# Splitting the late parameter loads into three groups, moving them to the SP queue, and placing their waits nearer first use

A Trainium2 kernel in raw Bass, reviewed for correctness before it was run.

## The reference

~~~python
import numpy as np
import jax
import jax.numpy as jnp
def _softmax(x, axis=-1):
    return jax.nn.softmax(x, axis=axis)
def _gelu(x):
    return jax.nn.gelu(x, approximate=True)
def _silu(x):
    return jax.nn.silu(x)
def _sigmoid(x):
    return jax.nn.sigmoid(x)
def _layernorm(x, axis=-1, eps=1e-05):
    m = jnp.mean(x, axis=axis, keepdims=True)
    v = jnp.var(x, axis=axis, keepdims=True)
    return (x - m) / jnp.sqrt(v + eps)
def _scatter_add(tgt, idx, src, axis=0):
    return tgt.at[idx].add(src)
def _segment_sum(src, seg, n):
    return jax.ops.segment_sum(src, seg, n)
kernel_name = 'mk_xattn_seq_d2_seqx_r8_fb2a8a'
def setup_inputs(seed: int=0):
    np.random.seed(seed)
    _w = jnp.asarray
    def _rec_inputs():
        import jax
        import jax.numpy as jnp
        _rk = jax.random.key(seed)
        x = 7.22e-05 + 1 * jax.random.normal(jax.random.fold_in(_rk, 1), (128, 64, 128), jnp.float32)
        _lenS = 64 - jax.random.randint(jax.random.fold_in(_rk, 7), (128,), 0, max(1, 64 // 4) + 1, jnp.int32)
        _lenS2 = 64 - jax.random.randint(jax.random.fold_in(_rk, 8), (128,), 0, max(1, 64 // 4) + 1, jnp.int32)
        _ctx_1024P = jax.random.normal(jax.random.fold_in(_rk, 11), (128, 16, 128), jnp.float32)
        _ctx_1024c = jax.random.dirichlet(jax.random.fold_in(_rk, 511), 0.3 * jnp.ones((16,), jnp.float32), (128, 64))
        _ctx_1024t = jnp.einsum('bsk,bkd->bsd', _ctx_1024c, _ctx_1024P)
        _ctx_1024t = _ctx_1024t * jax.lax.rsqrt(jnp.mean(jnp.square(_ctx_1024t)) + 1e-12) * 0.953939
        ctx_1024 = 4.13588e-05 + 0.999923 * (_ctx_1024t + 0.3 * jax.random.normal(jax.random.fold_in(_rk, 611), (128, 64, 128), jnp.float32))
        _validS = jnp.arange(64)[None, :] < _lenS[:, None]
        _validS2 = jnp.arange(64)[None, :] < _lenS2[:, None]
        _causal = jnp.tril(jnp.ones((64, 64), dtype=bool))
        mask_BxS2_ik0 = jnp.where(jnp.broadcast_to(_validS2[:, :], (128, 64)), 0, 1).astype(jnp.int32)
        return (x, ctx_1024, mask_BxS2_ik0)
    x, ctx_1024, mask_BxS2_ik0 = _rec_inputs()
    def _L0_xattn_setup():
        import jax, jax.numpy as jnp
        import numpy as np
        H = 16
        EPS = 1e-05
        key = jax.random.key(seed)
        ks = jax.random.split(key, 12)
        B, S, D = (4, 256, 128)
        sc = 1.0 / np.sqrt(D)
        return {'queries': jax.random.normal(ks[0], (B, S, D), jnp.float32), 'keys': jax.random.normal(ks[1], (B, S, D), jnp.float32), 'values': jax.random.normal(ks[2], (B, S, D), jnp.float32), 'attention_mask': jax.random.randint(ks[3], (B, S), 0, 2, jnp.int32), 'Wq': jax.random.normal(ks[4], (D, D), jnp.float32) * sc, 'bq': jnp.zeros((D,), jnp.float32), 'Wk': jax.random.normal(ks[5], (D, D), jnp.float32) * sc, 'bk': jnp.zeros((D,), jnp.float32), 'Wv': jax.random.normal(ks[6], (D, D), jnp.float32) * sc, 'bv': jnp.zeros((D,), jnp.float32), 'gamma': jnp.ones((D,), jnp.float32), 'beta': jnp.zeros((D,), jnp.float32)}
    _L0_xattn_all = _L0_xattn_setup()
    _L0_xattn_in = {k: v for k, v in _L0_xattn_all.items() if k in ('Wq', 'bq', 'Wk', 'bk', 'Wv', 'bv', 'gamma', 'beta')}
    del _L0_xattn_all
    def _L1_xattn_setup():
        import jax, jax.numpy as jnp
        import numpy as np
        import math
        D_MODEL = 128
        NUM_HEADS = 16
        D_FF = 512
        EPS = 1e-05
        def _linear_params(key, fan_in, fan_out):
            k1, k2 = jax.random.split(key)
            bound = 1.0 / math.sqrt(fan_in)
            W = jax.random.uniform(k1, (fan_in, fan_out), jnp.float32, -bound, bound)
            b = jax.random.uniform(k2, (fan_out,), jnp.float32, -bound, bound)
            return (W, b)
        def _layernorm(x, g, b):
            mu = jnp.mean(x, axis=-1, keepdims=True)
            var = jnp.mean((x - mu) ** 2, axis=-1, keepdims=True)
            return (x - mu) * jax.lax.rsqrt(var + EPS) * g + b
        def _mha(q_in, kv_in, wq, bq, wk, bk, wv, bv, wo, bo):
            B, Sq, D = q_in.shape
            Skv = kv_in.shape[1]
            H, dk = (NUM_HEADS, D // NUM_HEADS)
            Q = (q_in @ wq + bq).reshape(B, Sq, H, dk).transpose(0, 2, 1, 3)
            K = (kv_in @ wk + bk).reshape(B, Skv, H, dk).transpose(0, 2, 1, 3)
            V = (kv_in @ wv + bv).reshape(B, Skv, H, dk).transpose(0, 2, 1, 3)
            scores = jnp.einsum('bhqd,bhkd->bhqk', Q, K) / math.sqrt(dk)
            probs = jax.nn.softmax(scores, axis=-1)
            attn = jnp.einsum('bhqk,bhkd->bhqd', probs, V)
            attn = attn.transpose(0, 2, 1, 3).reshape(B, Sq, D)
            return attn @ wo + bo
        key = jax.random.key(seed)
        keys = jax.random.split(key, 16)
        src = jax.random.normal(keys[0], (4, 256, D_MODEL), jnp.float32)
        tgt = jax.random.normal(keys[1], (4, 256, D_MODEL), jnp.float32)
        sa_wq, sa_bq = _linear_params(keys[2], D_MODEL, D_MODEL)
        sa_wk, sa_bk = _linear_params(keys[3], D_MODEL, D_MODEL)
        sa_wv, sa_bv = _linear_params(keys[4], D_MODEL, D_MODEL)
        sa_wo, sa_bo = _linear_params(keys[5], D_MODEL, D_MODEL)
        ca_wq, ca_bq = _linear_params(keys[6], D_MODEL, D_MODEL)
        ca_wk, ca_bk = _linear_params(keys[7], D_MODEL, D_MODEL)
        ca_wv, ca_bv = _linear_params(keys[8], D_MODEL, D_MODEL)
        ca_wo, ca_bo = _linear_params(keys[9], D_MODEL, D_MODEL)
        ff_w1, ff_b1 = _linear_params(keys[10], D_MODEL, D_FF)
        ff_w2, ff_b2 = _linear_params(keys[11], D_FF, D_MODEL)
        ones = jnp.ones((D_MODEL,), jnp.float32)
        zeros = jnp.zeros((D_MODEL,), jnp.float32)
        return dict(src=src, tgt=tgt, sa_wq=sa_wq, sa_bq=sa_bq, sa_wk=sa_wk, sa_bk=sa_bk, sa_wv=sa_wv, sa_bv=sa_bv, sa_wo=sa_wo, sa_bo=sa_bo, ca_wq=ca_wq, ca_bq=ca_bq, ca_wk=ca_wk, ca_bk=ca_bk, ca_wv=ca_wv, ca_bv=ca_bv, ca_wo=ca_wo, ca_bo=ca_bo, ff_w1=ff_w1, ff_b1=ff_b1, ff_w2=ff_w2, ff_b2=ff_b2, ln1_g=ones, ln1_b=zeros, ln2_g=ones, ln2_b=zeros, ln3_g=ones, ln3_b=zeros)
    _L1_xattn_all = _L1_xattn_setup()
    _L1_xattn_in = {k: v for k, v in _L1_xattn_all.items() if k in ('sa_wq', 'sa_bq', 'sa_wk', 'sa_bk', 'sa_wv', 'sa_bv', 'sa_wo', 'sa_bo', 'ca_wq', 'ca_bq', 'ca_wk', 'ca_bk', 'ca_wv', 'ca_bv', 'ca_wo', 'ca_bo', 'ff_w1', 'ff_b1', 'ff_w2', 'ff_b2', 'ln1_g', 'ln1_b', 'ln2_g', 'ln2_b', 'ln3_g', 'ln3_b')}
    del _L1_xattn_all
    return {'x': x, 'ctx_1024': ctx_1024, 'mask_BxS2_ik0': mask_BxS2_ik0, 'L0_xattn_Wq': _L0_xattn_in['Wq'], 'L0_xattn_bq': _L0_xattn_in['bq'], 'L0_xattn_Wk': _L0_xattn_in['Wk'], 'L0_xattn_bk': _L0_xattn_in['bk'], 'L0_xattn_Wv': _L0_xattn_in['Wv'], 'L0_xattn_bv': _L0_xattn_in['bv'], 'L0_xattn_gamma': _L0_xattn_in['gamma'], 'L0_xattn_beta': _L0_xattn_in['beta'], 'L1_xattn_sa_wq': _L1_xattn_in['sa_wq'], 'L1_xattn_sa_bq': _L1_xattn_in['sa_bq'], 'L1_xattn_sa_wk': _L1_xattn_in['sa_wk'], 'L1_xattn_sa_bk': _L1_xattn_in['sa_bk'], 'L1_xattn_sa_wv': _L1_xattn_in['sa_wv'], 'L1_xattn_sa_bv': _L1_xattn_in['sa_bv'], 'L1_xattn_sa_wo': _L1_xattn_in['sa_wo'], 'L1_xattn_sa_bo': _L1_xattn_in['sa_bo'], 'L1_xattn_ca_wq': _L1_xattn_in['ca_wq'], 'L1_xattn_ca_bq': _L1_xattn_in['ca_bq'], 'L1_xattn_ca_wk': _L1_xattn_in['ca_wk'], 'L1_xattn_ca_bk': _L1_xattn_in['ca_bk'], 'L1_xattn_ca_wv': _L1_xattn_in['ca_wv'], 'L1_xattn_ca_bv': _L1_xattn_in['ca_bv'], 'L1_xattn_ca_wo': _L1_xattn_in['ca_wo'], 'L1_xattn_ca_bo': _L1_xattn_in['ca_bo'], 'L1_xattn_ff_w1': _L1_xattn_in['ff_w1'], 'L1_xattn_ff_b1': _L1_xattn_in['ff_b1'], 'L1_xattn_ff_w2': _L1_xattn_in['ff_w2'], 'L1_xattn_ff_b2': _L1_xattn_in['ff_b2'], 'L1_xattn_ln1_g': _L1_xattn_in['ln1_g'], 'L1_xattn_ln1_b': _L1_xattn_in['ln1_b'], 'L1_xattn_ln2_g': _L1_xattn_in['ln2_g'], 'L1_xattn_ln2_b': _L1_xattn_in['ln2_b'], 'L1_xattn_ln3_g': _L1_xattn_in['ln3_g'], 'L1_xattn_ln3_b': _L1_xattn_in['ln3_b']}
def reference(x, ctx_1024, mask_BxS2_ik0, L0_xattn_Wq, L0_xattn_bq, L0_xattn_Wk, L0_xattn_bk, L0_xattn_Wv, L0_xattn_bv, L0_xattn_gamma, L0_xattn_beta, L1_xattn_sa_wq, L1_xattn_sa_bq, L1_xattn_sa_wk, L1_xattn_sa_bk, L1_xattn_sa_wv, L1_xattn_sa_bv, L1_xattn_sa_wo, L1_xattn_sa_bo, L1_xattn_ca_wq, L1_xattn_ca_bq, L1_xattn_ca_wk, L1_xattn_ca_bk, L1_xattn_ca_wv, L1_xattn_ca_bv, L1_xattn_ca_wo, L1_xattn_ca_bo, L1_xattn_ff_w1, L1_xattn_ff_b1, L1_xattn_ff_w2, L1_xattn_ff_b2, L1_xattn_ln1_g, L1_xattn_ln1_b, L1_xattn_ln2_g, L1_xattn_ln2_b, L1_xattn_ln3_g, L1_xattn_ln3_b):
    import jax
    import jax.numpy as jnp
    def _L0_xattn_ref(queries, keys, values, attention_mask, Wq, bq, Wk, bk, Wv, bv, gamma, beta):
        import jax, jax.numpy as jnp
        import numpy as np
        H = 16
        EPS = 1e-05
        B, S, D = queries.shape
        dh = D // H
        q = jax.nn.relu(jnp.einsum('bsd,de->bse', queries, Wq) + bq)
        k = jax.nn.relu(jnp.einsum('bsd,de->bse', keys, Wk) + bk)
        v = jax.nn.relu(jnp.einsum('bsd,de->bse', values, Wv) + bv)
        q_ = q.reshape(B, S, H, dh).transpose(0, 2, 1, 3)
        k_ = k.reshape(B, S, H, dh).transpose(0, 2, 1, 3)
        v_ = v.reshape(B, S, H, dh).transpose(0, 2, 1, 3)
        scores = jnp.einsum('bhqd,bhkd->bhqk', q_, k_) / jnp.sqrt(jnp.float32(dh))
        m = attention_mask[:, None, :, None].astype(bool)
        scores = jnp.where(m, scores, jnp.float32(1e-09))
        a = jax.nn.softmax(scores, axis=-1)
        o = jnp.einsum('bhqk,bhkd->bhqd', a, v_)
        o = o.transpose(0, 2, 1, 3).reshape(B, S, D)
        x = o + queries
        mu = jnp.mean(x, axis=-1, keepdims=True)
        var = jnp.mean(jnp.square(x - mu), axis=-1, keepdims=True)
        return (x - mu) * jax.lax.rsqrt(var + EPS) * gamma + beta
    def _L1_xattn_ref(src, tgt, sa_wq, sa_bq, sa_wk, sa_bk, sa_wv, sa_bv, sa_wo, sa_bo, ca_wq, ca_bq, ca_wk, ca_bk, ca_wv, ca_bv, ca_wo, ca_bo, ff_w1, ff_b1, ff_w2, ff_b2, ln1_g, ln1_b, ln2_g, ln2_b, ln3_g, ln3_b):
        import jax, jax.numpy as jnp
        import numpy as np
        import math
        D_MODEL = 128
        NUM_HEADS = 16
        D_FF = 512
        EPS = 1e-05
        def _linear_params(key, fan_in, fan_out):
            k1, k2 = jax.random.split(key)
            bound = 1.0 / math.sqrt(fan_in)
            W = jax.random.uniform(k1, (fan_in, fan_out), jnp.float32, -bound, bound)
            b = jax.random.uniform(k2, (fan_out,), jnp.float32, -bound, bound)
            return (W, b)
        def _layernorm(x, g, b):
            mu = jnp.mean(x, axis=-1, keepdims=True)
            var = jnp.mean((x - mu) ** 2, axis=-1, keepdims=True)
            return (x - mu) * jax.lax.rsqrt(var + EPS) * g + b
        def _mha(q_in, kv_in, wq, bq, wk, bk, wv, bv, wo, bo):
            B, Sq, D = q_in.shape
            Skv = kv_in.shape[1]
            H, dk = (NUM_HEADS, D // NUM_HEADS)
            Q = (q_in @ wq + bq).reshape(B, Sq, H, dk).transpose(0, 2, 1, 3)
            K = (kv_in @ wk + bk).reshape(B, Skv, H, dk).transpose(0, 2, 1, 3)
            V = (kv_in @ wv + bv).reshape(B, Skv, H, dk).transpose(0, 2, 1, 3)
            scores = jnp.einsum('bhqd,bhkd->bhqk', Q, K) / math.sqrt(dk)
            probs = jax.nn.softmax(scores, axis=-1)
            attn = jnp.einsum('bhqk,bhkd->bhqd', probs, V)
            attn = attn.transpose(0, 2, 1, 3).reshape(B, Sq, D)
            return attn @ wo + bo
        sa = _mha(tgt, tgt, sa_wq, sa_bq, sa_wk, sa_bk, sa_wv, sa_bv, sa_wo, sa_bo)
        x = _layernorm(tgt + sa, ln1_g, ln1_b)
        ca = _mha(x, src, ca_wq, ca_bq, ca_wk, ca_bk, ca_wv, ca_bv, ca_wo, ca_bo)
        x = _layernorm(x + ca, ln2_g, ln2_b)
        ff = jax.nn.relu(x @ ff_w1 + ff_b1) @ ff_w2 + ff_b2
        x = _layernorm(x + ff, ln3_g, ln3_b)
        return x
    x = _L0_xattn_ref(x, ctx_1024, ctx_1024, mask_BxS2_ik0, L0_xattn_Wq, L0_xattn_bq, L0_xattn_Wk, L0_xattn_bk, L0_xattn_Wv, L0_xattn_bv, L0_xattn_gamma, L0_xattn_beta)
    x = _L1_xattn_ref(ctx_1024, x, L1_xattn_sa_wq, L1_xattn_sa_bq, L1_xattn_sa_wk, L1_xattn_sa_bk, L1_xattn_sa_wv, L1_xattn_sa_bv, L1_xattn_sa_wo, L1_xattn_sa_bo, L1_xattn_ca_wq, L1_xattn_ca_bq, L1_xattn_ca_wk, L1_xattn_ca_bk, L1_xattn_ca_wv, L1_xattn_ca_bv, L1_xattn_ca_wo, L1_xattn_ca_bo, L1_xattn_ff_w1, L1_xattn_ff_b1, L1_xattn_ff_w2, L1_xattn_ff_b2, L1_xattn_ln1_g, L1_xattn_ln1_b, L1_xattn_ln2_g, L1_xattn_ln2_b, L1_xattn_ln3_g, L1_xattn_ln3_b)
    return x
_drawn_inputs = setup_inputs
def setup_inputs(seed=0):
    import zlib
    import numpy as np
    out = dict(_drawn_inputs(seed))
    spreads = {'L0_xattn_bq': (0.0, 2.0),
     'L0_xattn_bk': (0.0, 0.8),
     'L0_xattn_bv': (0.0, 0.1),
     'L0_xattn_gamma': (1.0, 0.2),
     'L0_xattn_beta': (0.0, 0.1),
     'L1_xattn_ln1_g': (1.0, 0.2),
     'L1_xattn_ln1_b': (0.0, 0.1),
     'L1_xattn_ln2_g': (1.0, 0.2),
     'L1_xattn_ln2_b': (0.0, 0.1),
     'L1_xattn_ln3_g': (1.0, 0.2),
     'L1_xattn_ln3_b': (0.0, 0.1)}
    factors = {'L0_xattn_Wq': 2.942,
     'L1_xattn_sa_wq': 3.47,
     'L1_xattn_sa_bq': 8.0,
     'L1_xattn_sa_wk': 3.411,
     'L1_xattn_sa_bk': 64.0,
     'L1_xattn_ca_bq': 31.816,
     'L1_xattn_ca_bk': 64.0,
     'L1_xattn_ff_b1': 3.054}
    for name, (base, spread) in spreads.items():
        noise = np.random.default_rng([zlib.crc32(name.encode()), seed]).standard_normal(out[name].shape)
        drawn = base * np.exp(spread * noise) if base else spread * noise
        out[name] = jnp.asarray(drawn.astype(out[name].dtype))
    for name, factor in factors.items():
        out[name] = (out[name] * factor).astype(out[name].dtype)
    return out
~~~

## The kernel before

This version passed the check below.

Parts that the change does not touch are left out, as marked.

~~~python
from contextlib import ExitStack
import numpy as np
import concourse.bass as bass
from concourse import mybir
F32 = mybir.dt.float32
ALU = mybir.AluOpType
ACT = mybir.ActivationFunctionType
AX = mybir.AxisListType
B, S, D, H, FF = 128, 64, 128, 16, 512
DH = D // H
P = 128
TILES = B * S // P
LAYERS = 3
G = LAYERS * TILES
HALF = H // 2
PAIRS = HALF // 2
VC = 2 * DH
EPS = 1e-5
SCALE = float(1.0 / np.sqrt(np.float32(DH)))
SLOTS = 4
FCH = FF // P
PAIR_SLOTS = SLOTS // 2
GROUP = 4
GROUPS = TILES // GROUP
SELF, CROSS = 1, 2
ROWS = TILES + LAYERS + LAYERS + (LAYERS - 1) + FCH
class At:
    def __init__(self, n, stride, r=None):
        self.n, self.stride, self.r = n, stride, r
    def __add__(self, k):
        return At(self.n + k, self.stride, self.r)
    def __sub__(self, k):
        return At(self.n - k, self.stride, self.r)
    def value(self, k=0):
        return self.n + k if self.r is None else self.r * self.stride + (self.n + k)
    def rounds(self, k=0):
        n = (self.n - k) // self.stride
        return 16 * n if self.r is None else self.r * 16 + 16 * n
    @property
    def pair(self):
        return self.n // 2 % PAIR_SLOTS
    def scaled(self, factor, k=0):
        n = self.n * factor + k
        return n if self.r is None else self.r * (self.stride * factor) + n
    @property
    def layer(self):
# ... lines 47 to 53 left out
def due(count):
    return not isinstance(count, int) or count >= 1
def walk_tiles(eng, step, start, stop):
    for n in range(start, 2 * SLOTS):
        step(At(n, SLOTS))
    for layer in range(LAYERS):
        first, last = layer * TILES + 2 * SLOTS, (layer + 1) * TILES - 2 * SLOTS
        with eng.Fori(0, (last - first) // SLOTS) as r:
            for k in range(SLOTS):
                step(At(first + k, SLOTS, r))
        end = stop if layer == LAYERS - 1 else (layer + 1) * TILES + 2 * SLOTS
        for n in range(last, end):
            step(At(n, SLOTS))
def walk_groups(eng, step, start, stop):
    for n in range(start, 4):
        step(At(n, 2))
    with eng.Fori(0, (GROUPS - 8) // 2) as r:
        for k in range(2):
            step(At(4 + k, 2, r))
    for n in range(GROUPS - 4, stop):
        step(At(n, 2))
def exists(g):
    return 0 <= g.n < G
def group_exists(j):
    return 0 <= j.n < GROUPS
def build(nc, a, out):
    ctx = ExitStack()
    with ctx:
        def sb(name, shape, dt=F32):
            return ctx.enter_context(nc.sbuf_tensor(name, shape, dt))
        def bank(name):
            return ctx.enter_context(nc.psum_tensor(name, [P, 512], F32))
        def sem(name):
            return ctx.enter_context(nc.semaphore(name))
# ... lines 88 to 93 left out
        w_v = sb("w_v", [P, LAYERS, D])
        w_o = sb("w_o", [P, LAYERS, D])
        small_rows = sb("small_rows", [ROWS, P])
        small_cols = sb("small_cols", [P, ROWS])
        b_v_wide = sb("b_v_wide", [P, LAYERS - 1, P])
        neg_b_v = sb("neg_b_v", [P, H // 2, DH])
        b_o = sb("b_o", [P, LAYERS, D])
        ln_g = sb("ln_g", [P, LAYERS + 1, D])
        ln_b = sb("ln_b", [P, LAYERS + 1, D])
# ... lines 103 to 112 left out
        QT = sb("QT", [P, SLOTS, 2, P])
        KT = sb("KT", [P, SLOTS, P])
# ... lines 115 to 119 left out
        PT = sb("PT", [P, 2, 2, PAIRS, P])
        OT = sb("OT", [P, 2, 2, P])
# ... lines 122 to 127 left out
        mean_var = sb("mean_var", [P, SLOTS, 2])
        var_eps = sb("var_eps", [P, SLOTS])
        rstd = sb("rstd", [P, SLOTS])
        normed = sb("normed", [P, SLOTS, D])
        scaled = sb("scaled", [P, D])
        f_in = sb("f_in", [P, 2, GROUP, D])
        f_inT = sb("f_inT", [P, 2, GROUP * P])
        hidT = sb("hidT", [P, 2, FCH, GROUP * P])
        f_bias = sb("f_bias", [P, 2, GROUP, D])
        f_z = sb("f_z", [P, 2, GROUP, D])
        f_stats = sb("f_stats", [P, GROUP, 6])
        f_mv = sb("f_mv", [P, 2, GROUP, 2])
        f_ve = sb("f_ve", [P, 2, GROUP])
        f_rstd = sb("f_rstd", [P, 2, GROUP])
        f_norm = sb("f_norm", [P, 2, GROUP, D])
        f_scaled = sb("f_scaled", [P, GROUP, D])
        in_bank = bank("in_bank")
        proj_bank = bank("proj_bank")
        score_bank = [bank("score_bank0"), bank("score_bank1")]
        pt_bank = [bank("pt_bank0"), bank("pt_bank1")]
        ot_bank = bank("ot_bank")
        tail_bank = bank("tail_bank")
        loaded = sem("loaded")
        loaded_late = sem("loaded_late")
        consts_zero = sem("consts_zero")
        consts_band = sem("consts_band")
        consts_set = sem("consts_set")
        rows_loaded = sem("rows_loaded")
        mask_cast = sem("mask_cast")
        rows_turned = sem("rows_turned")
        cols_ready = sem("cols_ready")
        b_v_spread = sem("b_v_spread")
        b_v_projected = sem("b_v_projected")
        b_o_ready = sem("b_o_ready")
        neg_b_v_set = sem("neg_b_v_set")
        q_zeroed = sem("q_zeroed")
        v_zeroed = sem("v_zeroed")
        v_ones = sem("v_ones")
        x_loaded = [sem(f"x_loaded{s}") for s in range(PAIR_SLOTS)]
        c_loaded = [sem(f"c_loaded{s}") for s in range(PAIR_SLOTS)]
        state_loaded = [sem(f"state_loaded{s}") for s in range(PAIR_SLOTS)]
        cT_saved = [sem(f"cT_saved{s}") for s in range(PAIR_SLOTS)]
        cT_loaded = [sem(f"cT_loaded{s}") for s in range(PAIR_SLOTS)]
        in_transposed = sem("in_transposed")
        in_copied = sem("in_copied")
        projected = sem("projected")
        k_ready = sem("k_ready")
# ... lines 175 to 221 left out
        def tiles_at(t, i, count):
            return t[i:i + count].rearrange("t p d -> p t d") if isinstance(i, int) else \
                t[bass.ds(i, count)].rearrange("t p d -> p t d")
        def state_at(i, count):
            return state[:, i:i + count, :] if isinstance(i, int) else state[:, bass.ds(i, count), :]
        def state_tile(g):
            return state_at(g.value(-g.layer * TILES), 1).rearrange("p t d -> p (t d)")
        def cT_at(i, count):
            return cT[:, i:i + count, :] if isinstance(i, int) else cT[:, bass.ds(i, count), :]
        def row(v):
            return v.rearrange("(a n) -> a n", a=1).to_broadcast([P, v.shape[0]])
        L1 = "L1_xattn_"
        kinds = ["L0_xattn_W", L1 + "sa_w", L1 + "ca_w"]
        biases = ["L0_xattn_b", L1 + "sa_b", L1 + "ca_b"]
        b_rows = [a[biases[n] + "k"] for n in range(LAYERS)] + [a[biases[n] + "q"] for n in range(LAYERS)] + \
            [a[biases[n] + "v"] for n in range(1, LAYERS)]
        b_k, b_q, b_v, b_1 = [small_cols[:, TILES + n:] for n in (0, LAYERS, 2 * LAYERS, 3 * LAYERS - 1)]
        small = [(mask_i[:, :], a["mask_BxS2_ik0"].rearrange("(t b) s -> t (b s)", b=P // S)),
                 (small_rows[ROWS - FCH:ROWS, :], a[L1 + "ff_b1"].rearrange("(c p) -> c p", p=P))]
        small += [(small_rows[TILES + n:TILES + n + 1, :], v.rearrange("(a n) -> a n", a=1))
                  for n, v in enumerate(b_rows)]
        first_layer = [(w_k[:, 0, :], a[kinds[0] + "k"]), (w_q[:, 0, :], a[kinds[0] + "q"]),
                       (w_v[:, 0, :], a[kinds[0] + "v"]), (b_o[:, 0, :], row(a[biases[0] + "v"]))]
        late = []
        for n in range(1, LAYERS):
            late += [(w_o[:, n, :], a[kinds[n] + "o"]), (b_o[:, n, :], row(a[biases[n] + "o"]))]
        for n, (g, b) in enumerate([("L0_xattn_gamma", "L0_xattn_beta")] +
                                   [(L1 + f"ln{i}_g", L1 + f"ln{i}_b") for i in (1, 2, 3)]):
            late += [(ln_g[:, n, :], row(a[g])), (ln_b[:, n, :], row(a[b]))]
        for n in range(1, LAYERS):
            late += [(w_k[:, n, :], a[kinds[n] + "k"]), (w_q[:, n, :], a[kinds[n] + "q"]),
                     (w_v[:, n, :], a[kinds[n] + "v"])]
        late += [(w_1[:, :], a[L1 + "ff_w1"]),
                 (w_2[:, :, :], a[L1 + "ff_w2"].rearrange("(c p) n -> p c n", p=P)),
                 (b_2[:, :], row(a[L1 + "ff_b2"]))]
        LOADED, LOADED_LATE, ROWS_LOADED = 16 * len(first_layer), 16 * len(late), 16 * len(small)
        @block.sync
        def _(sp):
            def long_met(g):
                if g.r is not None:
                    sp.wait_ge(in_copied, 1)
            def load_pair(g):
                tile = g.value(-g.layer * TILES)
                slots = slice(2 * g.pair, 2 * g.pair + 2)
                long_met(g)
                if due(g.value(2 - SLOTS)):
                    sp.wait_ge(in_transposed, g.value(2 - SLOTS))
                if g.layer:
                    sp.dma_start(x_in[:, slots, :], state_at(tile, 2)).then_inc(x_loaded[g.pair], 16)
                else:
                    sp.dma_start(x_in[:, slots, :], tiles_at(x_t, tile, 2)).then_inc(x_loaded[g.pair], 16)
                    sp.dma_start(c_in[:, slots, :], tiles_at(c_t, tile, 2)).then_inc(c_loaded[g.pair], 16)
                    if g.n:
                        sp.dma_start(state_at(tile, 2), tiles_at(x_t, tile, 2))\
                            .then_inc(state_loaded[g.pair], 16)
            def save_cT(g):
                long_met(g)
                sp.wait_ge(in_copied, g.value(2))
                sp.dma_start(cT_at(g.value(), 2), xcT[:, 2 * g.pair:2 * g.pair + 2, 1, :])\
                    .then_inc(cT_saved[g.pair], 16)
            def load_cT(g):
                long_met(g)
                for s in range(PAIR_SLOTS):
                    sp.wait_ge(cT_saved[s], 16 * TILES // SLOTS)
                sp.wait_ge(projected, g.value(2 - SLOTS))
                sp.dma_start(xcT[:, 2 * g.pair:2 * g.pair + 2, 1, :], cT_at(g.value(-CROSS * TILES), 2))\
                    .then_inc(cT_loaded[g.pair], 16)
            def step(i):
                if i.n % 2:
                    return
                if exists(i + 6):
                    load_pair(i + 6)
                if exists(i + 2) and (i + 2).layer == 0:
                    save_cT(i + 2)
                if exists(i + 4) and (i + 4).layer == CROSS:
                    load_cT(i + 4)
            def load_group(j):
                sp.wait_ge(out_ready, G if j.n >= 4 else j.scaled(GROUP, (LAYERS - 1) * TILES + GROUP))
                if due(j.value(-1)):
                    sp.wait_ge(f_biased, j.value(-1))
                sp.dma_start(f_in[:, j.par, :, :], state_at(j.scaled(GROUP), GROUP))\
                    .then_inc(f_loaded[j.par], 16)
            def store_group(j):
                long_met(j)
                sp.wait_ge(f_out_ready, j.value(1))
                sp.dma_start(tiles_at(out_t, j.scaled(GROUP), GROUP), state_at(j.scaled(GROUP), GROUP))\
                    .then_inc(f_stored, 16)
            def group_step(j):
                if group_exists(j + 2):
                    load_group(j + 2)
                if group_exists(j - 2):
                    store_group(j - 2)
            load_pair(At(0, SLOTS))
            for dst, src in first_layer:
                sp.dma_start(dst, src).then_inc(loaded, 16)
            sp.dma_start(state_at(0, 2), tiles_at(x_t, 0, 2)).then_inc(state_loaded[0], 16)
            walk_tiles(sp, step, -4, G)
            walk_groups(sp, group_step, -2, GROUPS + 2)
            sp.wait_ge(f_stored, 16 * GROUPS)
        @block.tensor
        def _(pe):
            def transpose_inputs(g):
                if g.n % 2 == 0:
                    pe.wait_ge(x_loaded[g.pair], g.rounds(-SLOTS))
                    if g.layer == 0:
                        pe.wait_ge(c_loaded[g.pair], g.rounds(-SLOTS))
                if due(g.value()):
                    pe.wait_ge(in_copied, g.value())
                last = nc.tensor.transpose(in_bank[:, 0:P], x_in[:, g.slot, :], ident[:, :])
                if g.layer == 0:
                    last = nc.tensor.transpose(in_bank[:, P:2 * P], c_in[:, g.slot, :], ident[:, :])
                last.then_inc(in_transposed, 1)
            def project(g):
                kv = 0 if g.layer == SELF else 1
                if g.layer == CROSS and g.n % 2 == 0:
                    pe.wait_ge(cT_loaded[g.pair], g.rounds(-SLOTS + CROSS * TILES))
                pe.wait_ge(in_copied, g.value(1))
                if due(g.value()):
                    pe.wait_ge(v_ready, g.value())
                q_src, kv_src = xcT[:, g.slot, 0, :], xcT[:, g.slot, kv, :]
                nc.tensor.matmul(proj_bank[:, P:2 * P], w_k[:, g.layer, :], kv_src, start=True, stop=True)
                nc.tensor.matmul(proj_bank[:, 0:P], w_q[:, g.layer, :], q_src, start=True, stop=True)
                for b in range(2):
                    for e in range(2):
                        heads = w_v[:, g.layer, :].rearrange("p (c e d) -> p e c d", e=2, d=DH)[:, e, :, :]
                        last = nc.tensor.matmul(proj_bank[e * S:(e + 1) * S, 2 * P + b * S:2 * P + (b + 1) * S],
                                                kv_src[:, b * S:(b + 1) * S], heads, start=True, stop=True)
                last.then_inc(projected, 1)
            def score(g, h):
                pe.wait_ge(q_ready, g.value(1))
                pe.wait_ge(k_spread, g.value(1))
                if due(g.value()):
                    pe.wait_ge(shift_ready[h], g.value())
                for b in range(2):
                    last = nc.tensor.matmul(score_bank[h][b * S:(b + 1) * S, :],
                                            QT[:, g.slot, h, b * S:(b + 1) * S],
                                            Kx[:, g.par, b, :, :],
                                            start=True, stop=True)
# ... lines 360 to 398 left out
            def project_out(g):
                pe.wait_ge(attn_copied, g.value(1 - TILES))
                nc.tensor.matmul(tail_bank[:, 3 * P:4 * P], attnT[:, g.par, :], w_o[:, g.layer, :],
                                 start=True, stop=True).then_inc(y_done, 1)
            def step(i):
                if exists(i + 1):
                    score(i + 1, 0)
# ... lines 406 to 408 left out
                    transpose_back(i - 1)
                if exists(i + 1):
                    score(i + 1, 1)
                if exists(i):
                    transpose_probs(i, 1)
                if exists(i + 3):
                    project(i + 3)
                if exists(i - 1) and (i - 1).layer:
                    transpose_attn(i - 1)
                if exists(i):
                    weigh_values(i, 0)
                if exists(i + 4):
                    transpose_inputs(i + 4)
                if exists(i - 1) and (i - 1).layer:
                    project_out(i - 1)
                if exists(i):
                    weigh_values(i, 1)
            def turn_rows():
                pe.wait_ge(mask_cast, 1)
                pe.wait_ge(rows_loaded, ROWS_LOADED)
                nc.tensor.transpose(tail_bank[:, 0:ROWS], small_rows[:, :], ident[0:ROWS, 0:ROWS])\
                    .then_inc(rows_turned, 1)
            def project_b_v():
                pe.wait_ge(loaded_late, LOADED_LATE)
                pe.wait_ge(cols_ready, 2)
                pe.wait_ge(b_v_spread, LAYERS - 1)
                for n in range(1, LAYERS):
                    nc.tensor.matmul(tail_bank[:, n * P:(n + 1) * P], b_v_wide[:, n - 1, :], w_o[:, n, :],
                                     start=True, stop=True).then_inc(b_v_projected, 1)
            pe.wait_ge(consts_set, 1)
            transpose_inputs(At(0, SLOTS))
            turn_rows()
            pe.wait_ge(loaded, LOADED)
            for n in range(-3, 1):
                step(At(n, SLOTS))
            project_b_v()
            walk_tiles(pe, step, 1, G)
            hid_bank = score_bank + pt_bank
            y_bank = [ot_bank, tail_bank]
            def transpose_group(j):
                pe.wait_ge(f_loaded[j.par], j.rounds(-2))
                if j.n:
                    pe.wait_ge(f_copied, j.value())
                else:
                    pe.wait_ge(in_copied, G)
                for t in range(GROUP):
                    last = nc.tensor.transpose(in_bank[:, t * P:(t + 1) * P], f_in[:, j.par, t, :],
                                               ident[:, :])
                last.then_inc(f_transposed, 1)
            def hidden(j):
                pe.wait_ge(f_copied, j.value(1))
                for c in range(FCH):
                    if j.n:
                        pe.wait_ge(hid_ready[c], j.value())
                    elif c < 2:
                        pe.wait_ge(shift_ready[c], G)
                    else:
                        pe.wait_ge(pt_copied[c - 2], G)
                    nc.tensor.matmul(hid_bank[c][:, :], w_1[:, c * P:(c + 1) * P], f_inT[:, j.par, :],
# ... lines 468 to 481 left out
            def group_step(j):
# ... lines 483 to 486 left out
                if group_exists(j - 1):
                    down(j - 1)
            last_tile = At(G - 1, SLOTS)
            transpose_group(At(0, 2))
            transpose_back(last_tile)
            hidden(At(0, 2))
            transpose_attn(last_tile)
            transpose_group(At(1, 2))
            project_out(last_tile)
            walk_groups(pe, group_step, 1, GROUPS + 1)
        @block.scalar
        def _(act):
            def copy_inputs(g):
                n = 2 if g.layer == 0 else 1
                act.wait_ge(in_transposed, g.value(1))
                if due(g.value(1 - SLOTS)):
                    act.wait_ge(projected, g.value(1 - SLOTS))
                if g.layer == 0 and due(g.rounds()):
                    act.wait_ge(cT_saved[g.pair], g.rounds())
                nc.scalar.activation(xcT[:, g.slot, 0:n, :].rearrange("p n t -> p (n t)"),
                                     in_bank[:, 0:n * P], ACT.Copy).then_inc(in_copied, 1)
            def exponentials(g, h):
                if g.layer == 0:
                    act.wait_ge(cols_ready, 2)
                act.wait_ge(shift_ready[h], g.value(1))
                if due(g.value(-1)):
                    act.wait_ge(probs_transposed[h], g.value(-1))
                if g.layer:
                    scale = SCALE
                elif g.r is None:
                    scale = row_scale[:, g.n:g.n + 1]
                else:
                    scale = row_scale[:, bass.ds(g.value(), 1)]
                nc.scalar.activation(probs[:, g.par, h, :],
                                     shifted[:, g.par, h, :, :].rearrange("p h k -> p (h k)"),
                                     ACT.Exp, scale=scale).then_inc(exp_ready[h], 1)
            def take_projections(g):
                func = ACT.Relu if g.layer == 0 else ACT.Identity
                act.wait_ge(projected, g.value(1))
                if due(g.value(1 - SLOTS)):
                    act.wait_ge(k_spread, g.value(1 - SLOTS))
                nc.scalar.activation(KT[:, g.slot, :], proj_bank[:, P:2 * P], func,
                                     bias=b_k[:, g.layer:g.layer + 1]).then_inc(k_ready, 1)
                if due(g.value(1 - SLOTS)):
                    act.wait_ge(scored[1], g.value(1 - SLOTS))
                for h in range(2):
                    rows = slice(h * HALF * DH, (h + 1) * HALF * DH)
# ... lines 534 to 538 left out
                if due(g.value(1 - SLOTS)):
                    act.wait_ge(pv_done, g.value(1 - SLOTS))
                for e in range(2):
                    rows = slice(e * S, (e + 1) * S)
# ... lines 543 to 546 left out
            def copy_pt(g, h):
                act.wait_ge(probs_transposed[h], g.value(1))
                if due(g.value(-1)):
                    act.wait_ge(pv_done, g.value(-1))
                nc.scalar.activation(PT[:, g.par, h, :, :].rearrange("p c q -> p (c q)"),
                                     pt_bank[h][:, :], ACT.Copy).then_inc(pt_copied[h], 1)
            def copy_ot(g):
                act.wait_ge(pv_done, g.value(1))
                if due(g.value(-1)):
                    act.wait_ge(o_back, g.value(-1))
                nc.scalar.activation(OT[:, g.par, :, :].rearrange("p h q -> p (h q)"),
                                     ot_bank[:, 0:2 * P], ACT.Copy).then_inc(ot_copied, 1)
            def copy_attn(g):
                act.wait_ge(attn_transposed, g.value(1 - TILES))
                if due(g.value(-1 - TILES)):
                    act.wait_ge(y_done, g.value(-1 - TILES))
                nc.scalar.activation(attnT[:, g.par, :], tail_bank[:, 2 * P:3 * P], ACT.Copy)\
                    .then_inc(attn_copied, 1)
            def step(i):
                if exists(i):
                    copy_pt(i, 0)
                if exists(i + 1):
                    exponentials(i + 1, 0)
                if exists(i):
                    copy_pt(i, 1)
                if exists(i - 1) and (i - 1).layer:
                    copy_attn(i - 1)
                if exists(i + 3):
                    take_projections(i + 3)
                if exists(i + 4):
                    copy_inputs(i + 4)
                if exists(i + 1):
                    exponentials(i + 1, 1)
                if exists(i):
                    copy_ot(i)
            for dst, src in small + late:
                act.dma_start(dst, src).then_inc(loaded_late if (dst, src) in late else rows_loaded, 16)
            act.wait_ge(q_zeroed, 1)
            act.wait_ge(v_ones, 2)
            copy_inputs(At(0, SLOTS))
            act.wait_ge(cols_ready, 2)
            walk_tiles(act, step, -3, G)
            hid_bank = score_bank + pt_bank
            def copy_group(j):
                act.wait_ge(f_transposed, j.value(1))
                if due(j.value(-1)):
                    act.wait_ge(hid_done[FCH - 1], j.value(-1))
                nc.scalar.activation(f_inT[:, j.par, :], in_bank[:, :], ACT.Copy).then_inc(f_copied, 1)
            def hidden(j):
                for c in range(0, FCH, 2):
                    act.wait_ge(hid_done[c], j.value(1))
                    if due(j.value(-1)):
                        act.wait_ge(f_y_done, j.value(-1))
                    nc.scalar.activation(hidT[:, j.par, c, :], hid_bank[c][:, :], ACT.Relu,
                                         bias=b_1[:, c:c + 1]).then_inc(hid_ready[c], 1)
            def group_step(j):
                if group_exists(j):
                    hidden(j)
                if group_exists(j + 1):
                    copy_group(j + 1)
            copy_group(At(0, 2))
            hidden(At(0, 2))
            copy_attn(At(G - 1, SLOTS))
            copy_group(At(1, 2))
            walk_groups(act, group_step, 1, GROUPS)
        @block.vector
        def _(dve):
# ... lines 614 to 631 left out
            def normalise(g):
# ... lines 633 to 637 left out
                nc.vector.tensor_tensor(attn[:, g.par, :, :], tail_view()[:, :, 0:DH], inv, ALU.mult)\
                    .then_inc(attn_ready if g.layer else tail_free, 1)
            def residual(g):
                if due(g.value(1 - SLOTS)):
                    dve.wait_ge(norm_ready, g.value(1 - SLOTS))
                dve.wait_ge(res_biased, g.value(1))
                if g.layer == 0:
                    dve.wait_ge(tail_free, g.value(1))
                    nc.vector.tensor_tensor(z[:, g.slot, :], attn[:, g.par, :, :].rearrange("p h d -> p (h d)"),
                                            x_bias[:, g.slot, :], ALU.add).then_inc(z_ready, 1)
                else:
                    dve.wait_ge(y_done, g.value(1 - TILES))
                    nc.vector.tensor_tensor(z[:, g.slot, :], tail_bank[:, 3 * P:4 * P], x_bias[:, g.slot, :],
# ... lines 651 to 671 left out
            def layer_norm(g):
# ... lines 673 to 675 left out
                nc.vector.tensor_scalar(normed[:, g.slot, :], z[:, g.slot, :], mean_var[:, g.slot, 0:1],
                                        rstd[:, g.slot:g.slot + 1], ALU.subtract, ALU.mult)\
                    .then_inc(norm_ready, 1)
            def step(i):
                if exists(i + 1):
                    maxima(i + 1, 0)
# ... lines 682 to 703 left out
            for e in range(2):
                nc.vector.memset(Vx[e * S:(e + 1) * S, :, :, :, e, DH:DH + 1]
                                 .rearrange("p s b c v -> p (s b c v)"), 1.0).then_inc(v_ones, 1)
            dve.wait_ge(rows_loaded, ROWS_LOADED)
            nc.vector.tensor_copy(small_rows[0:TILES, :], mask_i[:, :]).then_inc(mask_cast, 1)
            dve.wait_ge(rows_turned, 1)
# ... lines 710 to 717 left out
            for e in range(2):
                rows = slice(e * S, (e + 1) * S)
                heads = b_o[:, 0, :].rearrange("p (c e d) -> p e c d", e=2, d=DH)[rows, e, :, :]
                nc.vector.tensor_scalar(neg_b_v[rows, :, :], heads, -1.0, None, ALU.mult)\
                    .then_inc(neg_b_v_set, 1)
            dve.wait_ge(v_ones, 2)
            dve.wait_ge(neg_b_v_set, 2)
            for n in range(-3, 1):
                step(At(n, SLOTS))
            for n in range(1, LAYERS):
                dve.wait_ge(b_v_projected, LAYERS - 1)
                nc.vector.tensor_tensor(b_o[:, n, :], tail_bank[:, n * P:(n + 1) * P], b_o[:, n, :], ALU.add)\
                    .then_inc(b_o_ready, 1)
            walk_tiles(dve, step, 1, G)
            hid_bank = score_bank + pt_bank
            y_bank = [ot_bank, tail_bank]
# ... lines 734 to 769 left out
            def group_step(j):
# ... lines 771 to 774 left out
                if group_exists(j - 1):
                    group_norm(j - 1)
            invert(At(G - 1, SLOTS))
            normalise(At(G - 1, SLOTS))
            layer_norm(At(G - 2, SLOTS))
            hidden(At(0, 2))
            residual(At(G - 1, SLOTS))
            moments(At(G - 1, SLOTS))
            layer_norm(At(G - 1, SLOTS))
            walk_groups(dve, group_step, 1, GROUPS + 2)
        @block.gpsimd
        def _(pool):
            def spread_keys(g):
                pool.wait_ge(k_ready, g.value(1))
                if due(g.value(-1)):
                    pool.wait_ge(scored[1], g.value(-1))
                for b in range(2):
                    keys = KT[:, g.slot, b * S:(b + 1) * S].unsqueeze(1).to_broadcast([P, HALF, S])
                    own = own_head[:, :].unsqueeze(2).to_broadcast([P, HALF, S])
                    last = nc.gpsimd.tensor_tensor(Kx[:, g.par, b, :, :], keys, own, ALU.mult)
                last.then_inc(k_spread, 1)
            def root(g):
                pool.wait_ge(var_ready, g.value(1))
                if due(g.value(1 - SLOTS)):
                    pool.wait_ge(norm_ready, g.value(1 - SLOTS))
                nc.gpsimd.tensor_tensor(rstd[:, g.slot:g.slot + 1], var_eps[:, g.slot:g.slot + 1],
                                        neg_half[:, 0:1], ALU.pow).then_inc(rstd_ready, 1)
            def bias_residual(g):
                pool.wait_ge(consts_set, 2)
                if g.layer == 0:
                    pool.wait_ge(state_loaded[g.pair], g.rounds(-SLOTS))
                else:
                    pool.wait_ge(out_ready, g.value(1 - TILES))
                if due(g.value(1 - SLOTS)):
                    pool.wait_ge(z_ready, g.value(1 - SLOTS))
                nc.gpsimd.tensor_tensor(x_bias[:, g.slot, :], state_tile(g), b_o[:, g.layer, :], ALU.add)\
                    .then_inc(res_biased, 1)
            def scale(g):
                pool.wait_ge(norm_ready, g.value(1))
                if due(g.value()):
                    pool.wait_ge(out_ready, g.value())
                nc.gpsimd.tensor_tensor(scaled[:, :], normed[:, g.slot, :], ln_g[:, g.layer, :], ALU.mult)\
                    .then_inc(gamma_done, 1)
                pool.wait_ge(consts_set, 2)
                pool.wait_ge(gamma_done, g.value(1))
                nc.gpsimd.tensor_tensor(state_tile(g), scaled[:, :], ln_b[:, g.layer, :], ALU.add)\
                    .then_inc(out_ready, 1)
            def step(i):
                if exists(i - 2):
                    root(i - 2)
                if exists(i + 2):
                    spread_keys(i + 2)
                if exists(i):
                    bias_residual(i)
                if exists(i - 3):
                    scale(i - 3)
            nc.gpsimd.memset(ident[:, :], 0.0).then_inc(consts_zero, 1)
            nc.gpsimd.memset(head_mask[:, :, :], 1.0).then_inc(consts_zero, 1)
            nc.gpsimd.memset(neg_half[:, :], -0.5).then_inc(consts_zero, 1)
            pool.wait_ge(consts_zero, 3)
            nc.gpsimd.affine_select(out=ident[:, :], in_=ident[:, :], compare_op=ALU.not_equal, fill=1.0,
                                    base=0, pattern=[[-1, P]], channel_multiplier=1).then_inc(consts_set, 1)
            nc.gpsimd.affine_select(out=head_mask[:, :, :], in_=head_mask[:, :, :], compare_op=ALU.is_ge,
                                    fill=0.0, base=0, pattern=[[-DH * HALF, 2], [-DH, HALF]],
                                    channel_multiplier=1).then_inc(consts_band, 1)
            pool.wait_ge(consts_band, 1)
            nc.gpsimd.affine_select(out=head_mask[:, :, :], in_=head_mask[:, :, :], compare_op=ALU.is_ge,
                                    fill=0.0, base=DH - 1, pattern=[[DH * HALF, 2], [DH, HALF]],
                                    channel_multiplier=-1).then_inc(consts_band, 1)
            pool.wait_ge(consts_band, 2)
            nc.gpsimd.tensor_tensor(own_head[:, :], head_mask[:, 0, :], head_mask[:, 1, :], ALU.add)\
                .then_inc(consts_set, 1)
            pool.wait_ge(consts_set, 2)
            pool.wait_ge(loaded, LOADED)
            for n in range(-3, 3):
                step(At(n, SLOTS))
            pool.wait_ge(loaded_late, LOADED_LATE)
            walk_tiles(pool, step, 3, G + 3)
            def bias_group(j):
                pool.wait_ge(f_loaded[j.par], j.rounds(-2))
                pool.wait_ge(f_transposed, j.value(1))
                if due(j.value(-1)):
                    pool.wait_ge(f_z_ready, j.value(-1))
                nc.gpsimd.tensor_tensor(f_bias[:, j.par, :, :], f_in[:, j.par, :, :],
                                        b_2[:, :].unsqueeze(1).to_broadcast([P, GROUP, D]), ALU.add)\
                    .then_inc(f_biased, 1)
            def group_root(j):
                pool.wait_ge(f_var_ready, j.value(1))
                if due(j.value(-1)):
                    pool.wait_ge(f_norm_ready, j.value(-1))
                nc.gpsimd.tensor_tensor(f_rstd[:, j.par, :], f_ve[:, j.par, :], neg_half[:, :], ALU.pow)\
                    .then_inc(f_rstd_ready, 1)
            def group_scale(j):
                pool.wait_ge(f_norm_ready, j.value(1))
                if due(j.value()):
                    pool.wait_ge(f_out_ready, j.value())
                gamma = ln_g[:, LAYERS, :].unsqueeze(1).to_broadcast([P, GROUP, D])
                beta = ln_b[:, LAYERS, :].unsqueeze(1).to_broadcast([P, GROUP, D])
                nc.gpsimd.tensor_tensor(f_scaled[:, :, :], f_norm[:, j.par, :, :], gamma, ALU.mult)\
                    .then_inc(f_gamma_done, 1)
                pool.wait_ge(consts_set, 2)
                pool.wait_ge(f_gamma_done, j.value(1))
                nc.gpsimd.tensor_tensor(state_at(j.scaled(GROUP), GROUP), f_scaled[:, :, :], beta, ALU.add)\
                    .then_inc(f_out_ready, 1)
            def group_step(j):
# ... lines 880 to 883 left out
                if group_exists(j - 2):
                    group_scale(j - 2)
            walk_groups(pool, group_step, 0, GROUPS + 2)
def kernel(**inputs):
    import concourse.bacc as bacc
# ... lines 889 to 891 left out
    for name, value in inputs.items():
# ... lines 893 to 896 left out
        args[name] = nc.dram_tensor(name, v.shape, mybir.dt.from_np(v.dtype), kind="ExternalInput").ap()
    out = nc.dram_tensor("out", (B * S, D), F32, kind="ExternalOutput").ap()
# ... lines 899 to 902 left out
~~~

## The change

The parameters in `late`, which layer 0 does not need at once, were all loaded from the ACT queue under one semaphore, so PE and Pool waited early for weights that are first used 64 tiles later. This version splits them three ways: output projections with their biases (`w_o_loaded`), layer 0's gamma and beta (`first_norm_loaded`), and the rest (`loaded_late`). SP issues the first two groups behind the opening tile loads and issues the rest after its step 2. PE and Pool wait for `loaded_late` only when they reach tile `TILES`, and ACT is left with only the small row loads before it starts computing.

~~~diff
--- before.py
+++ after.py
@@ -147,8 +147,10 @@
         pt_bank = [bank("pt_bank0"), bank("pt_bank1")]
         ot_bank = bank("ot_bank")
         tail_bank = bank("tail_bank")
         loaded = sem("loaded")
+        w_o_loaded = sem("w_o_loaded")
+        first_norm_loaded = sem("first_norm_loaded")
         loaded_late = sem("loaded_late")
         consts_zero = sem("consts_zero")
         consts_band = sem("consts_band")
         consts_set = sem("consts_set")
@@ -241,21 +243,23 @@
         small += [(small_rows[TILES + n:TILES + n + 1, :], v.rearrange("(a n) -> a n", a=1))
                   for n, v in enumerate(b_rows)]
         first_layer = [(w_k[:, 0, :], a[kinds[0] + "k"]), (w_q[:, 0, :], a[kinds[0] + "q"]),
                        (w_v[:, 0, :], a[kinds[0] + "v"]), (b_o[:, 0, :], row(a[biases[0] + "v"]))]
-        late = []
+        out_projections, late = [], []
         for n in range(1, LAYERS):
-            late += [(w_o[:, n, :], a[kinds[n] + "o"]), (b_o[:, n, :], row(a[biases[n] + "o"]))]
+            out_projections += [(w_o[:, n, :], a[kinds[n] + "o"]), (b_o[:, n, :], row(a[biases[n] + "o"]))]
         for n, (g, b) in enumerate([("L0_xattn_gamma", "L0_xattn_beta")] +
                                    [(L1 + f"ln{i}_g", L1 + f"ln{i}_b") for i in (1, 2, 3)]):
             late += [(ln_g[:, n, :], row(a[g])), (ln_b[:, n, :], row(a[b]))]
         for n in range(1, LAYERS):
             late += [(w_k[:, n, :], a[kinds[n] + "k"]), (w_q[:, n, :], a[kinds[n] + "q"]),
                      (w_v[:, n, :], a[kinds[n] + "v"])]
+        first_norm, late = late[:2], late[2:]
         late += [(w_1[:, :], a[L1 + "ff_w1"]),
                  (w_2[:, :, :], a[L1 + "ff_w2"].rearrange("(c p) n -> p c n", p=P)),
                  (b_2[:, :], row(a[L1 + "ff_b2"]))]
         LOADED, LOADED_LATE, ROWS_LOADED = 16 * len(first_layer), 16 * len(late), 16 * len(small)
+        W_O_LOADED = 16 * len(out_projections)
         @block.sync
         def _(sp):
             def long_met(g):
                 if g.r is not None:
@@ -313,10 +317,19 @@
                     store_group(j - 2)
             load_pair(At(0, SLOTS))
             for dst, src in first_layer:
                 sp.dma_start(dst, src).then_inc(loaded, 16)
+            load_pair(At(2, SLOTS))
             sp.dma_start(state_at(0, 2), tiles_at(x_t, 0, 2)).then_inc(state_loaded[0], 16)
-            walk_tiles(sp, step, -4, G)
+            for dst, src in out_projections:
+                sp.dma_start(dst, src).then_inc(w_o_loaded, 16)
+            for dst, src in first_norm:
+                sp.dma_start(dst, src).then_inc(first_norm_loaded, 16)
+            for n in range(-2, 3):
+                step(At(n, SLOTS))
+            for dst, src in late:
+                sp.dma_start(dst, src).then_inc(loaded_late, 16)
+            walk_tiles(sp, step, 3, G)
             walk_groups(sp, group_step, -2, GROUPS + 2)
             sp.wait_ge(f_stored, 16 * GROUPS)
         @block.tensor
         def _(pe):
@@ -332,8 +345,10 @@
                     last = nc.tensor.transpose(in_bank[:, P:2 * P], c_in[:, g.slot, :], ident[:, :])
                 last.then_inc(in_transposed, 1)
             def project(g):
                 kv = 0 if g.layer == SELF else 1
+                if g.n == TILES:
+                    pe.wait_ge(loaded_late, LOADED_LATE)
                 if g.layer == CROSS and g.n % 2 == 0:
                     pe.wait_ge(cT_loaded[g.pair], g.rounds(-SLOTS + CROSS * TILES))
                 pe.wait_ge(in_copied, g.value(1))
                 if due(g.value()):
@@ -428,9 +443,9 @@
                 pe.wait_ge(rows_loaded, ROWS_LOADED)
                 nc.tensor.transpose(tail_bank[:, 0:ROWS], small_rows[:, :], ident[0:ROWS, 0:ROWS])\
                     .then_inc(rows_turned, 1)
             def project_b_v():
-                pe.wait_ge(loaded_late, LOADED_LATE)
+                pe.wait_ge(w_o_loaded, W_O_LOADED)
                 pe.wait_ge(cols_ready, 2)
                 pe.wait_ge(b_v_spread, LAYERS - 1)
                 for n in range(1, LAYERS):
                     nc.tensor.matmul(tail_bank[:, n * P:(n + 1) * P], b_v_wide[:, n - 1, :], w_o[:, n, :],
@@ -578,10 +593,10 @@
                 if exists(i + 1):
                     exponentials(i + 1, 1)
                 if exists(i):
                     copy_ot(i)
-            for dst, src in small + late:
-                act.dma_start(dst, src).then_inc(loaded_late if (dst, src) in late else rows_loaded, 16)
+            for dst, src in small:
+                act.dma_start(dst, src).then_inc(rows_loaded, 16)
             act.wait_ge(q_zeroed, 1)
             act.wait_ge(v_ones, 2)
             copy_inputs(At(0, SLOTS))
             act.wait_ge(cols_ready, 2)
@@ -809,8 +824,10 @@
                     pool.wait_ge(z_ready, g.value(1 - SLOTS))
                 nc.gpsimd.tensor_tensor(x_bias[:, g.slot, :], state_tile(g), b_o[:, g.layer, :], ALU.add)\
                     .then_inc(res_biased, 1)
             def scale(g):
+                if g.n == TILES:
+                    pool.wait_ge(loaded_late, LOADED_LATE)
                 pool.wait_ge(norm_ready, g.value(1))
                 if due(g.value()):
                     pool.wait_ge(out_ready, g.value())
                 nc.gpsimd.tensor_tensor(scaled[:, :], normed[:, g.slot, :], ln_g[:, g.layer, :], ALU.mult)\
@@ -847,9 +864,9 @@
             pool.wait_ge(consts_set, 2)
             pool.wait_ge(loaded, LOADED)
             for n in range(-3, 3):
                 step(At(n, SLOTS))
-            pool.wait_ge(loaded_late, LOADED_LATE)
+            pool.wait_ge(first_norm_loaded, 32)
             walk_tiles(pool, step, 3, G + 3)
             def bias_group(j):
                 pool.wait_ge(f_loaded[j.par], j.rounds(-2))
                 pool.wait_ge(f_transposed, j.value(1))
~~~

## The check

The check is the build for the chip, then a run in the instruction-level simulator with its race detector on. The run must end, and the outputs must be finite and agree with the reference within bounds. The ways it can end:

A. it passes
B. a data race: two accesses to the same memory (SBUF, PSUM or DRAM) that nothing orders, a PSUM bank conflict among them
C. a semaphore race: a wait that different increments can meet, or an increment or clear that is not ordered with a wait and can change what the wait sees
D. deadlock or hang: instructions wait on each other for ever, whether the build finds the cycle, the simulator stops, or the run times out
E. NaN or inf turns up in an output or on the way
F. wrong values: finite, but they differ from the reference by more than the check allows
G. a read of memory that was never written or still holds another tile's data, or an access out of bounds
H. the build refuses the kernel: no space, an operand or instruction that the hardware rules do not allow, or a check of the builder such as low-precision accumulation
I. the chip stops the program with an error

## The review, before the run

**Group contents.** `late` holds 8 norm rows and 6 weights when `first_norm, late = late[:2], late[2:]` runs. `first_norm` is therefore exactly `ln_g[:, 0]` and `ln_b[:, 0]`. Adding `w_1`, `w_2` and `b_2` gives 12 + 3 = 15 entries. `LOADED_LATE` is computed afterwards and equals 240. `W_O_LOADED` is 4 × 16 = 64, and the literal 32 matches two DMAs. Every wait asks for the full total of its own semaphore, so no partial completion can satisfy it.

**SP order.** The old `step(-4)` did only `load_pair(2)`, and `step(-3)` returned because it is odd. The explicit `load_pair(At(2, SLOTS))`, `range(-2, 3)` and the walk from 3 cover the same steps once each. `load_pair(2)` now precedes the tile 0 state DMA, but they use `state_loaded[1]` and `state_loaded[0]` and touch different state tiles. On `state_loaded[0]`, tile 0 still comes before tile 4.

**Deadlock, the place to doubt most.** SP issues `late` only after `step(2)`. That step waits for `in_transposed >= 6` (`load_pair(8)`) and `in_copied >= 6` (`save_cT(4)`).
- Transpose 5 is in PE `step(1)`, behind `project_b_v`. That now waits on `w_o_loaded`, which SP issues before any blocking wait.
- Pool's wait before its walk is `first_norm_loaded`, also issued before any blocking wait. Steps -3 to 2 call no `scale`.
- `copy_inputs(4)` and `copy_inputs(5)` need `cT_saved[0] >= 16`. `save_cT(0)` in SP `step(-2)` supplies it after only two tiles.
- No visible wait up to that point names `loaded_late`. A wait in the omitted DVE prologue would close a cycle, but DVE's visible work reads none of the late tensors.

**Do the conditional waits run?** `if g.n == TILES` needs `At.n` to be 64.
- `project(i + 3)` reaches 64 at i = 61, and `scale(i - 3)` reaches it at i = 67. Both lie in the unrolled range 56 to 71.
- Layer 0's loop has n = 8 to 11 and layer 1's has 72 to 75. With +3 or -3 neither gives 64.
- Each wait is thus emitted once, before the first layer 1 use on its engine.

**Readers of each late tensor.**
- `w_k`, `w_q`, `w_v` for layers 1 and 2, `w_1` and `w_2`: PE only, after the wait in `project(64)`.
- `ln_g[1..3]`, `ln_b[1..3]` and `b_2`: Pool only, after the wait in `scale(64)`.
- `ln_g[0]`, `ln_b[0]`: Pool `scale(0)` at step 3, after `first_norm_loaded`.
- `w_o`: PE in `project_b_v` and `project_out`, after `w_o_loaded`.
- `b_o[1..2]`: Pool no longer waits on their DMA directly. The chain is DMA, `w_o_loaded`, PE matmul, `b_v_projected`, the in-place DVE add, then `z_ready >= 61` before `bias_residual(64)`. Pool already needed the DVE-to-Pool part of this chain in order to see the sum.

**Overlap.** Late DMAs now write `ln_g[1..3]` while Pool reads `ln_g[:, 0]`. These are separate 512-byte ranges in each partition. The old code already overlapped `w_k[:, 1]` writes with `w_k[:, 0]` reads in the same way.

**Lost side ordering.** The old loads carried ACT's state from before any compute, so `loaded_late` ordered none of ACT's compute. The small rows have their own full `rows_loaded` wait. `len(small)` is 10, and all ten are still issued by ACT.

**PSUM and numerics.** Engine program order around `tail_bank` is unchanged, as are the arithmetic, shapes and dtypes.

**Build.** There are two more semaphores. The moved transfers are plain or broadcast-source copies of kinds SP already issues or ACT already issued.

Least trust: the SP position of `late` behind compute-dependent waits. It holds on every visible line.

Chances: A 93%, B 2%, C 1%, D 2%, E 0.3%, F 0.5%, G 0.7%, H 0.4%, I 0.1%.

Forecast: A

## The result

The version failed with a semaphore race.

~~~text
SemaphoreRace: Pool (I-8764) waits for semaphore $122 state_loaded0 >= 16, which can be met by SP (I-61) (incremented it to 16) and also by SP (I-71) (incremented it to 32): on hardware the wait may pass after either.
~~~

## The repair

A later version passed the same check. Against the failing version:

~~~diff
--- before.py
+++ after.py
@@ -269,21 +269,24 @@
                 slots = slice(2 * g.pair, 2 * g.pair + 2)
                 long_met(g)
                 if due(g.value(2 - SLOTS)):
                     sp.wait_ge(in_transposed, g.value(2 - SLOTS))
                 if g.layer:
                     sp.dma_start(x_in[:, slots, :], state_at(tile, 2)).then_inc(x_loaded[g.pair], 16)
                 else:
                     sp.dma_start(x_in[:, slots, :], tiles_at(x_t, tile, 2)).then_inc(x_loaded[g.pair], 16)
                     sp.dma_start(c_in[:, slots, :], tiles_at(c_t, tile, 2)).then_inc(c_loaded[g.pair], 16)
-                    if g.n:
-                        sp.dma_start(state_at(tile, 2), tiles_at(x_t, tile, 2))\
-                            .then_inc(state_loaded[g.pair], 16)
+            def load_state(g):
+                long_met(g)
+                if due(g.value(2 - SLOTS)):
+                    sp.wait_ge(res_biased, g.value(2 - SLOTS))
+                sp.dma_start(state_at(g.value(), 2), tiles_at(x_t, g.value(), 2))\
+                    .then_inc(state_loaded[g.pair], 16)
             def save_cT(g):
                 long_met(g)
                 sp.wait_ge(in_copied, g.value(2))
                 sp.dma_start(cT_at(g.value(), 2), xcT[:, 2 * g.pair:2 * g.pair + 2, 1, :])\
                     .then_inc(cT_saved[g.pair], 16)
             def load_cT(g):
                 long_met(g)
                 for s in range(PAIR_SLOTS):
                     sp.wait_ge(cT_saved[s], 16 * TILES // SLOTS)
@@ -293,18 +296,20 @@
             def step(i):
                 if i.n % 2:
                     return
                 if exists(i + 6):
                     load_pair(i + 6)
                 if exists(i + 2) and (i + 2).layer == 0:
                     save_cT(i + 2)
                 if exists(i + 4) and (i + 4).layer == CROSS:
                     load_cT(i + 4)
+                if exists(i + 4) and (i + 4).layer == 0:
+                    load_state(i + 4)
             def load_group(j):
                 sp.wait_ge(out_ready, G if j.n >= 4 else j.scaled(GROUP, (LAYERS - 1) * TILES + GROUP))
                 if due(j.value(-1)):
                     sp.wait_ge(f_biased, j.value(-1))
                 sp.dma_start(f_in[:, j.par, :, :], state_at(j.scaled(GROUP), GROUP))\
                     .then_inc(f_loaded[j.par], 16)
             def store_group(j):
                 long_met(j)
                 sp.wait_ge(f_out_ready, j.value(1))
@@ -313,19 +318,19 @@
             def group_step(j):
                 if group_exists(j + 2):
                     load_group(j + 2)
                 if group_exists(j - 2):
                     store_group(j - 2)
             load_pair(At(0, SLOTS))
             for dst, src in first_layer:
                 sp.dma_start(dst, src).then_inc(loaded, 16)
             load_pair(At(2, SLOTS))
-            sp.dma_start(state_at(0, 2), tiles_at(x_t, 0, 2)).then_inc(state_loaded[0], 16)
+            load_state(At(0, SLOTS))
             for dst, src in out_projections:
                 sp.dma_start(dst, src).then_inc(w_o_loaded, 16)
             for dst, src in first_norm:
                 sp.dma_start(dst, src).then_inc(first_norm_loaded, 16)
             for n in range(-2, 3):
                 step(At(n, SLOTS))
             for dst, src in late:
                 sp.dma_start(dst, src).then_inc(loaded_late, 16)
             walk_tiles(sp, step, 3, G)
~~~

## Which parts matter

Each of these was run through the same check:

- only the part of the repair at lines 278 to 280 (from `if g.n:`) of the failing version: deadlocked ("DeadlockException: Deadlock detected! / simulate(): machine quiescent with 8 timeline(s) still parked — deadlock: /   core 0 I-103: parked on SemWait { wait: SyncWait { sync_type: semaphore, id: 128, ant_name: Some("in_transposed"), wait_mode: sem_ge_imm, wait_value: Some(10), wait_reg: None }, receive_overhead_ns: 0 }")
- the repair without its part at lines 302 to 302 (from `def load_group(j):`) of the failing version: deadlocked ("DeadlockException: Deadlock detected! / simulate(): machine quiescent with 8 timeline(s) still parked — deadlock: /   core 0 I-103: parked on SemWait { wait: SyncWait { sync_type: semaphore, id: 128, ant_name: Some("in_transposed"), wait_mode: sem_ge_imm, wait_value: Some(10), wait_reg: None }, receive_overhead_ns: 0 }")
- the repair without its part at lines 322 to 322 (from `sp.dma_start(state_at(0, 2), tiles_at(x_t, 0, 2)).then_inc(state_loade`) of the failing version: passed the check

## Why

**The fault.** `load_pair` issues the state load of each layer 0 pair after the first (tile 0's stands on its own line) and counts it on a semaphore shared by every second pair: `.then_inc(state_loaded[g.pair], 16)`. With `PAIR_SLOTS` = 2, tiles 0 and 1 use `state_loaded[0]`, and so do tiles 4 and 5. The reader is Pool in `bias_residual`: `pool.wait_ge(state_loaded[g.pair], g.rounds(-SLOTS))`. For tiles 0 and 1, `rounds(-4)` is 16 × ((n + 4) // 4) = 16. For tiles 4 and 5 it is 32.

The only wait before the state load of tile 4 is `sp.wait_ge(in_transposed, g.value(2 - SLOTS))`, which is `in_transposed >= 2`. That says PE has transposed tiles 0 and 1, which it has done by the end of its step -3 (`transpose_inputs(i + 4)` there is tile 1). Pool reaches `bias_residual(0)` only in its step 0, after `spread_keys(2)`. Nothing visible makes SP wait for Pool to get that far; through PE it depends only on Pool's first `consts_set`. The wait does protect `x_loaded` and `c_loaded`, because PE passes those waits before it transposes.

So the increment to 32 may land before Pool's wait for 16, and either DMA can meet that wait. The instruction numbers agree. I-61 is the tile 0 state load. Four `out_projections`, two `first_norm`, one wait and the `x_in` and `c_in` loads of tile 4 follow, so I-71 is the tile 4 state load. Whether I-8764 is the wait of tile 0 or of tile 1 is not shown, since both ask for 16.

**What the change did.** It did not write the state load of tile 4, SP's wait before it or Pool's wait. The earlier version has the same `load_pair`, the same wait of 2 and the same Pool wait, and it passed. The change moved `load_pair(At(2, SLOTS))` ahead of the tile 0 state load, and moved the parameter DMAs. Which of the moves mattered is not settled.

**The repair.** The state DMA leaves `load_pair` and becomes `load_state`, which waits `sp.wait_ge(res_biased, g.value(2 - SLOTS))`. For tile 4 that is `res_biased >= 2`: Pool has finished `bias_residual` for tiles 0 and 1, hence passed both waits for 16, before the next increment is issued. This is a cure, because it orders the increment after the wait in every round. `step` calls it with `load_state(i + 4)`.

**The runs.** Removing the state loads at lines 278 to 280 alone, or the whole repair without the call at line 302, deadlocks. In both variants only tiles 0 and 1 get a state load, so `state_loaded[1]` is never incremented. Pool's step 2 runs `spread_keys(4)` and then stops at `bias_residual(2)`, before `spread_keys(5)` of its step 3. PE's step 4 opens with the score of tile 5, which waits for `k_spread >= 6`; PE can therefore not reach step 5, where tile 9 is transposed. An `in_transposed` wait for 10 then stays parked, as the message shows; on SP that is `load_pair` of tile 12. The left-out DVE lines may stop PE earlier.

These two parts belong together. Replacing line 322 by `load_state(At(0, SLOTS))` changes nothing, since no wait is due for tile 0, and the repair passed without it.

The new semaphores, the split of `late` and the waits at `g.n == TILES` stand unchanged in the passing version.

## On a chip

Yes, it could do harm: the Trainium skill's DMA page says that when two DMAs in flight share a semaphore, early engine completions of the second can fill the count before the first has landed, so Pool could add `b_o` to state of tile 0 or 1 that is still stale. That rests on the skill page and on the missing order in the code; no chip run is shown.

## The review in hindsight

The step that went wrong is "On `state_loaded[0]`, tile 0 still comes before tile 4." It checked the order in which SP issues the two DMAs and took that as enough. A question it left out was whether tile 4's increment is held back until Pool has passed its wait for 16.

The visible code answers it: for tile 4, `load_pair` waits only on `in_transposed`, at 2, while the consumer is `bias_residual` on Pool, which PE's transposes do not imply.

"Every wait asks for the full total of its own semaphore" is right for the three parameter semaphores. The same test applied to `state_loaded` fails, because 16 is not its total and a second DMA can be in flight. For `state_loaded` the review checked only what the edit reordered, although the edit moved many transfers around this unchanged shared semaphore.

Its account of the parameter groups, the conditional waits and the absence of a deadlock stands: the later version keeps them and passed.

## What to carry to other kernels

For each semaphore that successive DMAs share and on which a wait asks for less than their total, find what stops the next DMA from being issued until its issuer has waited for the previous one or the consumer has passed its wait for it, or what already shows the consumer before its wait that the previous one has landed; order of issue on one queue does not by itself do either. Check one wait that holds back several DMAs against the reader behind each of their semaphores: here `in_transposed` covered PE's waits on `x_loaded` and `c_loaded` and not Pool's wait on `state_loaded`. When a change moves DMAs, check unchanged semaphores in the same queue as well.
